# Per-slot completion semaphores for the staged stores of projected Q/K content and V to DRAM scratch, and the waits on them in both phases

A Trainium2 kernel in raw Bass, reviewed for correctness before it was run.

## The reference

~~~python
import numpy as np
import jax
import jax.numpy as jnp
def _softmax(x, axis=-1):
    return jax.nn.softmax(x, axis=axis)
def _gelu(x):
    return jax.nn.gelu(x, approximate=True)
def _silu(x):
    return jax.nn.silu(x)
def _sigmoid(x):
    return jax.nn.sigmoid(x)
def _layernorm(x, axis=-1, eps=1e-05):
    m = jnp.mean(x, axis=axis, keepdims=True)
    v = jnp.var(x, axis=axis, keepdims=True)
    return (x - m) / jnp.sqrt(v + eps)
def _scatter_add(tgt, idx, src, axis=0):
    return tgt.at[idx].add(src)
def _segment_sum(src, seg, n):
    return jax.ops.segment_sum(src, seg, n)
kernel_name = 'mk_recurrent_d1_jaxref_r8_95ae8a'
def setup_inputs(seed: int=0):
    np.random.seed(seed)
    _w = jnp.asarray
    def _L0_attn_setup():
        import jax, jax.numpy as jnp
        import numpy as np
        D_MODEL, N_HEADS, LATENT, ROPE = (512, 128, 64, 64)
        HEAD_DIM = D_MODEL // N_HEADS
        B, S = (2, 128)
        key = jax.random.key(seed)
        ks = jax.random.split(key, 9)
        def w(k, i, o):
            return jax.random.normal(k, (i, o), dtype=jnp.float32) * (1.0 / np.sqrt(i))
        return {'x': jax.random.normal(ks[0], (B, S, D_MODEL), dtype=jnp.float32), 'Wq_down': w(ks[1], D_MODEL, LATENT), 'Wq_up': w(ks[2], LATENT, N_HEADS * HEAD_DIM), 'Wq_rope': w(ks[3], D_MODEL, N_HEADS * ROPE), 'Wkv_down': w(ks[4], D_MODEL, LATENT), 'Wk_up': w(ks[5], LATENT, N_HEADS * HEAD_DIM), 'Wv_up': w(ks[6], LATENT, N_HEADS * HEAD_DIM), 'Wk_rope': w(ks[7], D_MODEL, ROPE), 'Wo': w(ks[8], N_HEADS * HEAD_DIM, D_MODEL)}
    _L0_attn_in = _L0_attn_setup()
    def _L0_ffn_setup():
        import jax, jax.numpy as jnp
        import numpy as np
        LORA_SCALING = 1.0 / 2.0
        def _qlora_linear(x, wq, A, B):
            w = jnp.tile(wq, (1, 4))
            base = x @ w.T
            lora = x @ A.T @ B.T
            return base + lora * LORA_SCALING
        key = jax.random.key(seed)
        ks = jax.random.split(key, 10)
        d, h, r = (512, 1376, 2)
        return {'x': jax.random.normal(ks[0], (16, 1, d), dtype=jnp.float32), 'w1q': jax.random.normal(ks[1], (h, d // 4), dtype=jnp.float32) * 0.02, 'a1': jax.random.normal(ks[2], (r, d), dtype=jnp.float32) * 0.02, 'b1': jax.random.normal(ks[3], (h, r), dtype=jnp.float32) * 0.02, 'w3q': jax.random.normal(ks[4], (h, d // 4), dtype=jnp.float32) * 0.02, 'a3': jax.random.normal(ks[5], (r, d), dtype=jnp.float32) * 0.02, 'b3': jax.random.normal(ks[6], (h, r), dtype=jnp.float32) * 0.02, 'w2q': jax.random.normal(ks[7], (d, h // 4), dtype=jnp.float32) * 0.02, 'a2': jax.random.normal(ks[8], (r, h), dtype=jnp.float32) * 0.02, 'b2': jax.random.normal(ks[9], (d, r), dtype=jnp.float32) * 0.02}
    _L0_ffn_in = _L0_ffn_setup()
    _d = {'L0_attn_x': _L0_attn_in['x'], 'L0_attn_Wq_down': _L0_attn_in['Wq_down'], 'L0_attn_Wq_up': _L0_attn_in['Wq_up'], 'L0_attn_Wq_rope': _L0_attn_in['Wq_rope'], 'L0_attn_Wkv_down': _L0_attn_in['Wkv_down'], 'L0_attn_Wk_up': _L0_attn_in['Wk_up'], 'L0_attn_Wv_up': _L0_attn_in['Wv_up'], 'L0_attn_Wk_rope': _L0_attn_in['Wk_rope'], 'L0_attn_Wo': _L0_attn_in['Wo'], 'L0_ffn_w1q': _L0_ffn_in['w1q'], 'L0_ffn_a1': _L0_ffn_in['a1'], 'L0_ffn_b1': _L0_ffn_in['b1'], 'L0_ffn_w3q': _L0_ffn_in['w3q'], 'L0_ffn_a3': _L0_ffn_in['a3'], 'L0_ffn_b3': _L0_ffn_in['b3'], 'L0_ffn_w2q': _L0_ffn_in['w2q'], 'L0_ffn_a2': _L0_ffn_in['a2'], 'L0_ffn_b2': _L0_ffn_in['b2']}
    _x0 = _d['L0_attn_x']
    _d['L0_attn_x'] = jax.random.normal(jax.random.fold_in(jax.random.key(seed), 1), (8, 256, 512), dtype=_x0.dtype)
    del _x0
    return _d
def reference(L0_attn_x, L0_attn_Wq_down, L0_attn_Wq_up, L0_attn_Wq_rope, L0_attn_Wkv_down, L0_attn_Wk_up, L0_attn_Wv_up, L0_attn_Wk_rope, L0_attn_Wo, L0_ffn_w1q, L0_ffn_a1, L0_ffn_b1, L0_ffn_w3q, L0_ffn_a3, L0_ffn_b3, L0_ffn_w2q, L0_ffn_a2, L0_ffn_b2):
    def _L0_attn_ref(x, Wq_down, Wq_up, Wq_rope, Wkv_down, Wk_up, Wv_up, Wk_rope, Wo):
        import jax, jax.numpy as jnp
        import numpy as np
        D_MODEL, N_HEADS, LATENT, ROPE = (512, 128, 64, 64)
        HEAD_DIM = D_MODEL // N_HEADS
        B, S = (2, 128)
        b, s, _ = x.shape
        c_q = x @ Wq_down
        c_kv = x @ Wkv_down
        q_c = (c_q @ Wq_up).reshape(b, s, N_HEADS, HEAD_DIM)
        q_r = (x @ Wq_rope).reshape(b, s, N_HEADS, ROPE)
        k_c = (c_kv @ Wk_up).reshape(b, s, N_HEADS, HEAD_DIM)
        v_c = (c_kv @ Wv_up).reshape(b, s, N_HEADS, HEAD_DIM)
        k_r = x @ Wk_rope
        scale = jnp.asarray((HEAD_DIM + ROPE) ** 0.5, x.dtype)
        scores = (jnp.einsum('bqhd,bkhd->bhqk', q_c, k_c) + jnp.einsum('bqhd,bkd->bhqk', q_r, k_r)) / scale
        attn = jax.nn.softmax(scores, axis=-1)
        out = jnp.einsum('bhqk,bkhd->bqhd', attn, v_c)
        out = out.reshape(b, s, N_HEADS * HEAD_DIM)
        return out @ Wo
    def _L0_ffn_ref(x, w1q, a1, b1, w3q, a3, b3, w2q, a2, b2):
        import jax, jax.numpy as jnp
        import numpy as np
        LORA_SCALING = 1.0 / 2.0
        def _qlora_linear(x, wq, A, B):
            w = jnp.tile(wq, (1, 4))
            base = x @ w.T
            lora = x @ A.T @ B.T
            return base + lora * LORA_SCALING
        gate = jax.nn.silu(_qlora_linear(x, w1q, a1, b1))
        up = _qlora_linear(x, w3q, a3, b3)
        return _qlora_linear(gate * up, w2q, a2, b2)
    x = L0_attn_x
    xn = _layernorm(x, axis=-1)
    s = _L0_attn_ref(xn, L0_attn_Wq_down, L0_attn_Wq_up, L0_attn_Wq_rope, L0_attn_Wkv_down, L0_attn_Wk_up, L0_attn_Wv_up, L0_attn_Wk_rope, L0_attn_Wo)
    g = _silu(_L0_ffn_ref(xn, L0_ffn_w1q, L0_ffn_a1, L0_ffn_b1, L0_ffn_w3q, L0_ffn_a3, L0_ffn_b3, L0_ffn_w2q, L0_ffn_a2, L0_ffn_b2))
    x = x + s * g
    return x
_drawn_inputs = setup_inputs
def setup_inputs(seed=0):
    import zlib
    import numpy as np
    out = dict(_drawn_inputs(seed))
    spreads = {}
    factors = {}
    for name, (base, spread) in spreads.items():
        noise = np.random.default_rng([zlib.crc32(name.encode()), seed]).standard_normal(out[name].shape)
        drawn = base * np.exp(spread * noise) if base else spread * noise
        out[name] = jnp.asarray(drawn.astype(out[name].dtype))
    for name, factor in factors.items():
        out[name] = (out[name] * factor).astype(out[name].dtype)
    return out
~~~

## The kernel before

This version failed with a semaphore race:

~~~text
SemaphoreRace: Activation (I-262) waits for semaphore $102 c_stored >= 16, which can be met by SP (I-72) (incremented it to 16) and also by SP (I-82) (incremented it to 96): on hardware the wait may pass after either.
~~~

Parts that the change does not touch are left out, as marked.

~~~python
import concourse.bass as bass
from concourse import mybir
from contextlib import ExitStack
F32 = mybir.dt.float32
F32R = mybir.dt.float32r
ALU = mybir.AluOpType
ACT = mybir.ActivationFunctionType
AX = mybir.AxisListType
B, S, D = 8, 256, 512
T = B * S
H, HD, LAT, ROPE = 128, 4, 64, 64
KD = D // 128
GH, SH = 16, 4
G, NS = H // GH, GH // SH
PH = 2
G2 = H // (PH * NS)
NBP = B // 2
NT = G2 * NBP
SCALE = float(HD + ROPE) ** -0.5
FF = 1376
RANK = 2
FB = FF // 4
FR = [128, 128, FB - 256]
CH = 512
NC = T // CH
EPS = 1e-5
def hold(eng, passed, semaphore, value):
    eng.wait_ge(semaphore, value)
    eng.sem_inc(passed, 1)
def wait(eng, semaphore, value):
    if not (isinstance(value, int) and value <= 0):
        eng.wait_ge(semaphore, value)
def over_chunks(eng, body):
    body(0)
    with eng.Fori(1, NC) as c:
        body(c)
def over_chunks_more(eng, body):
    body(0, True)
    with eng.Fori(1, NC - 1) as c:
        body(c, True)
    body(NC - 1, False)
def load_w(sp, w_stage, wq_rope, g, s, w_staged):
    sp.dma_start(w_stage[:, s % 2, :, :],
                 wq_rope[bass.ds(g // 2, 1), s].rearrange("o p (k a n) -> (o p) k a n", k=KD, a=2)
                 [:, :, bass.ds(g % 2, 1), :].rearrange("p k a n -> p k (a n)")).then_inc(w_staged[s % 2], 16)
def load_c(sp, c_dram, c_in, g, bp, c_loaded):
    for a in range(2):
        sp.dma_start(c_in[64 + 32 * a:96 + 32 * a, :],
                     c_dram[a, bass.ds(32 * g, 32), bp * CH:(bp + 1) * CH]).then_inc(c_loaded, 16)
def load_attention(sp, o_dram, dst, n, c, loaded):
    for kt in range(KD):
        sp.dma_start(dst[:, kt, :],
                     o_dram[4 * kt:4 * kt + 4, :, bass.ds(c * CH, CH)]
                     .rearrange("g (e r) n -> (g e) r n", e=PH)[:, 16 * n:16 * n + 16, :]).then_inc(loaded, 16)
def attn_ffn_layer(nc, x, wq_down, wq_up, wq_rope, wkv_down, wk_up, wv_up, wk_rope, wo,
                   w1qT, a1T, b1T, w3qT, a3T, b3T, w2qT, a2T, b2T, out):
    v_dram = nc.dram_tensor("v_scratch", [T, H * HD], F32, kind="Internal").ap()
    c_dram = nc.dram_tensor("c_scratch", [2, H * HD, T], F32, kind="Internal").ap()
    o_dram = nc.dram_tensor("o_scratch", [G2, 64, T], F32, kind="Internal").ap()
    x_tok = x.rearrange("b s d -> (b s) d").rearrange("(n p) d -> p n d", p=128)
    out_tok = out.rearrange("b s d -> (b s) d").rearrange("(n p) d -> p n d", p=128)
    top = ExitStack()
    with top:
        def sb(ctx, name, shape, dt=F32):
            return ctx.enter_context(nc.sbuf_tensor(name, shape, dt))
        def sem(name):
            return top.enter_context(nc.semaphore(name))
        xh = sb(top, "xh", [128, KD, T], F32R)
        xl = sb(top, "xl", [128, KD, T], F32R)
        passed = sem("passed")
        attn = ExitStack()
        with attn:
            kc = sb(attn, "kc", [128, T], F32R)
            krlh = sb(attn, "krlh", [128, T], F32R)
            c_in = sb(attn, "c_in", [128, CH])
            w_stage = sb(attn, "w_stage", [128, 2, KD, PH * ROPE])
            wh = sb(attn, "wh", [128, NS, KD, PH * ROPE], F32R)
            wl = sb(attn, "wl", [128, NS, KD, PH * ROPE], F32R)
            ident = sb(attn, "ident", [128, 128])
            probs = sb(attn, "probs", [128, NS, 2, 2, PH * S])
            v_stored = sem("v_stored")
            c_stored = sem("c_stored")
            c_loaded = sem("c_loaded")
            ct_hi = sem("ct_hi")
            ct_lo = sem("ct_lo")
            ct_copy = sem("ct_copy")
            w_staged = [sem(f"w_staged{s}") for s in range(2)]
            w_hi = sem("w_hi")
            w_ready = sem("w_ready")
            project_inputs(nc, sb, sem, passed, x_tok, wq_down, wkv_down, wk_rope, wv_up, wq_up, wk_up, v_dram, c_dram,
                           xh, xl, kc, krlh, c_in, ident, w_stage, wh, wl, wq_rope, w_staged, w_hi, w_ready, probs,
                           v_stored, c_stored, c_loaded, ct_hi, ct_lo, ct_copy)
            attention(nc, sb, sem, passed, xh, xl, kc, krlh, c_in, probs, w_stage, wh, wl, wq_rope, w_staged, w_hi,
                      w_ready, ident, v_dram, c_dram, o_dram, v_stored, c_stored, c_loaded, ct_hi, ct_lo, ct_copy)
        finish(nc, sb, sem, passed, x_tok, xh, xl, o_dram, wo, w1qT, a1T, b1T, w3qT, a3T, b3T, w2qT, a2T, b2T,
               out_tok)
def project_inputs(nc, sb, sem, passed, x_tok, wq_down, wkv_down, wk_rope, wv_up, wq_up, wk_up, v_dram, c_dram,
                   xh, xl, kc, krlh, c_in, ident, w_stage, wh, wl, wq_rope, w_staged, w_hi, w_ready, probs,
                   v_stored, c_stored, c_loaded, ct_hi, ct_lo, ct_copy):
    NTL = CH // 128
    NE = 3 * NTL
    NST = 6
    krh = kc[0:64, :]
    x_in = probs[:, :, :, :, :].rearrange("p a b c n -> p (a b c n)").rearrange("p (t d) -> p t d", d=D)
    ctx = ExitStack()
    with ctx:
        xn = sb(ctx, "xn", [128, NTL, D])
        stats = sb(ctx, "stats", [128, T // 128, 6])
        mv = sb(ctx, "mv", [128, T // 128, 2])
        var = sb(ctx, "var", [128, T // 128])
        std = sb(ctx, "std", [128, T // 128])
        rs = sb(ctx, "rs", [128, 4, T // 128])
        ws = sb(ctx, "ws", [128, KD, 256])
        wsh = sb(ctx, "wsh", [128, KD, 256], F32R)
        wsl = sb(ctx, "wsl", [128, KD, 256], F32R)
        uph = sb(ctx, "uph", [128, 3, D], F32R)
        upl = sb(ctx, "upl", [128, 3, D], F32R)
        cs = sb(ctx, "cs", [128, 2, CH], F32R)
        stage = sb(ctx, "stage", [128, NST, CH])
        up_raw = stage[:, 0:3, :]
        tp = [ctx.enter_context(nc.psum_tensor(f"tp{i}", [128, 512], F32)) for i in range(2)]
        cp = ctx.enter_context(nc.psum_tensor("cp", [128, CH], F32))
        kp = ctx.enter_context(nc.psum_tensor("kp", [128, CH], F32))
        ev = [ctx.enter_context(nc.psum_tensor(f"ev{i}", [128, 512], F32)) for i in range(4)]
        x_loaded = [sem(f"x_loaded{i}") for i in range(NTL + NC - 1)]
        small_loaded = sem("small_loaded")
        up_loaded = sem("up_loaded")
        zeroed = sem("zeroed")
        ident_ready = sem("ident_ready")
        ws_hi = sem("ws_hi")
# ... lines 131 to 149 left out
            return t[:, a, :].rearrange("p (g s j r) -> p g s j r", g=G, s=NS, j=2)[:, :, :, j, :]
        def by_group(t, a, j):
            return t[:, a, :].rearrange("p (g j s r) -> p g j s r", g=G, s=NS, j=2)[:, :, j, :, :]
        block = ctx.enter_context(nc.Block())
        @block.sync
        def _(sp):
            for i in range(NTL):
                sp.dma_start(x_in[:, i, :], x_tok[:, i, :]).then_inc(x_loaded[i], 16)
            sp.dma_start(ws[:, :, 0:64], wq_down.rearrange("(k p) n -> p k n", p=128)).then_inc(small_loaded, 16)
            sp.dma_start(ws[:, :, 64:128], wkv_down.rearrange("(k p) n -> p k n", p=128)).then_inc(small_loaded, 16)
            sp.dma_start(ws[:, :, 128:192], wk_rope.rearrange("(k p) n -> p k n", p=128)).then_inc(small_loaded, 16)
            sp.dma_start(ws[:, :, 192:256], wk_rope.rearrange("(k p) n -> p k n", p=128)).then_inc(small_loaded, 16)
            sp.dma_start(x_in[:, NTL:2 * NTL, :], x_tok[:, NTL:2 * NTL, :]).then_inc(x_loaded[NTL], 16)
            for a, w_up in enumerate((wq_up, wk_up, wv_up)):
                for lo in (0, 64):
                    sp.dma_start(up_raw[lo:lo + 64, a, :], w_up).then_inc(up_loaded, 16)
            for c in range(2, NC):
                sp.dma_start(x_in[:, c * NTL:(c + 1) * NTL, :],
                             x_tok[:, c * NTL:(c + 1) * NTL, :]).then_inc(x_loaded[NTL + c - 1], 16)
            for s in range(2):
                load_w(sp, w_stage, wq_rope, 0, s, w_staged)
            for c in range(NC):
                for n in range(NE):
                    sp.wait_ge(st_ready, c * NE + n + 1)
                    i = n % NTL
                    tile = stage[:, (c * NE + n) % NST, :]
                    if n < 2 * NTL:
                        sp.dma_start(c_dram[n // NTL, 128 * i:128 * i + 128, c * CH:(c + 1) * CH],
                                     tile).then_inc(c_stored, 16)
                    else:
                        sp.dma_start(v_dram[c * CH + 128 * i:c * CH + 128 * i + 128, :], tile).then_inc(v_stored, 16)
                if c < 2:
                    sp.wait_ge(w_ready, c + 1)
                    load_w(sp, w_stage, wq_rope, 0, c + 2, w_staged)
                if c == 0:
                    sp.wait_ge(c_stored, 16 * 2 * NTL)
                    load_c(sp, c_dram, c_in, 0, 0, c_loaded)
        @block.gpsimd
        def _(pool):
            nc.gpsimd.memset(ident[:, :], 0.0).then_inc(zeroed, 1)
            pool.wait_ge(zeroed, 1)
            nc.gpsimd.affine_select(out=ident[:, :], in_=ident[:, :], compare_op=ALU.not_equal, fill=1.0,
                                    base=0, pattern=[[-1, 128]], channel_multiplier=1).then_inc(ident_ready, 1)
            pool.wait_ge(ident_ready, 1)
            pool.wait_ge(ws_hi, 1)
            nc.gpsimd.tensor_tensor(wsl[:, :, :], ws[:, :, :], wsh[:, :, :], ALU.subtract).then_inc(ws_ready, 1)
            pool.wait_ge(up_hi, 5)
            for a in range(2):
                for j in range(2):
                    nc.gpsimd.tensor_tensor(by_group(upl, a, j), by_launch(up_raw, a, j), by_group(uph, a, j),
                                            ALU.subtract).then_inc(up_lo, 1)
            nc.gpsimd.tensor_tensor(upl[:, 2, :], up_raw[:, 2, :], uph[:, 2, :], ALU.subtract).then_inc(up_lo, 1)
            pool.wait_ge(up_lo, 5)
            for s in range(NS):
                pool.wait_ge(w_staged[s % 2], 16 * (s // 2 + 1))
                nc.gpsimd.tensor_copy(wh[:, s], w_stage[:, s % 2]).then_inc(w_hi, 1)
                pool.wait_ge(w_hi, s + 1)
                nc.gpsimd.tensor_tensor(wl[:, s], w_stage[:, s % 2], wh[:, s], ALU.subtract).then_inc(w_ready, 1)
            pool.wait_ge(w_ready, NS)
            pool.wait_ge(ct_hi, 1)
            c = kc[64:128, :].rearrange("p (i n) -> p i n", i=4)
            for i in (1, 3):
                nc.gpsimd.tensor_copy(c[:, i, :], c[:, 0, :]).then_inc(ct_copy, 1)
            pool.wait_ge(ct_copy, 2)
        @block.scalar
        def _(act):
            def hi_transposed(c, i):
                act.wait_ge(transposed, c * NTL + i + 1)
                nc.scalar.activation(xh[:, :, c * CH + i * 128:c * CH + i * 128 + 128],
                                     tp[i % 2][:, :].rearrange("p (k n) -> p k n", k=KD),
                                     ACT.Copy).then_inc(xh_done, 1)
            def root(c):
                ts = slice(c * NTL, (c + 1) * NTL)
                act.wait_ge(var_ready, c + 1)
                nc.scalar.activation(std[:, ts], var[:, ts], ACT.Sqrt).then_inc(std_ready, 1)
            def chunk(c):
                xs = slice(c * CH, (c + 1) * CH)
                act.wait_ge(c_done, c + 1)
                wait(act, ev_done, c * NE)
                nc.scalar.activation(cs[0:64, 0, :], cp[0:64, :], ACT.Copy).then_inc(c_hi, 1)
                nc.scalar.activation(cs[64:128, 1, :], cp[64:128, :], ACT.Copy).then_inc(c_hi, 1)
                act.wait_ge(kr_done, c + 1)
                nc.scalar.activation(krh[:, xs], kp[0:64, :], ACT.Copy).then_inc(krh_done, 1)
                nc.scalar.activation(krlh[64:128, xs], kp[64:128, :], ACT.Copy).then_inc(krh_done, 1)
                for n in range(NE):
                    if n % 2 == 0 and n < 2 * NTL and c + 1 < NC:
                        hi_transposed(c + 1, n // 2)
                    u = c * NE + n
                    act.wait_ge(ev_done, u + 1)
                    if u >= NST:
                        tile_stored(act, u - NST)
                    nc.scalar.activation(stage[:, u % NST, :], ev[n % 4][:, :], ACT.Copy).then_inc(st_ready, 1)
            def tile_stored(eng, u):
                c, n = u // NE, u % NE
                if n < 2 * NTL:
                    eng.wait_ge(c_stored, 16 * (c * 2 * NTL + n + 1))
                else:
                    eng.wait_ge(v_stored, 16 * (c * NTL + n - 2 * NTL + 1))
            root(0)
            act.wait_ge(small_loaded, 64)
            nc.scalar.activation(wsh[:, :, :], ws[:, :, :], ACT.Copy).then_inc(ws_hi, 1)
            for i in range(NTL):
                hi_transposed(0, i)
            act.wait_ge(up_loaded, 96)
            for a in range(2):
                for j in range(2):
                    nc.scalar.activation(by_group(uph, a, j), by_launch(up_raw, a, j), ACT.Copy).then_inc(up_hi, 1)
            nc.scalar.activation(uph[:, 2, :], up_raw[:, 2, :], ACT.Copy).then_inc(up_hi, 1)
            root(1)
            for c in range(NC):
                chunk(c)
                if c + 2 < NC:
                    root(c + 2)
            act.wait_ge(c_loaded, 32)
            nc.scalar.activation(kc[64:128, 0:CH], c_in[64:128, :], ACT.Copy).then_inc(ct_hi, 1)
        @block.vector
        def _(dve):
            steps = [0]
            def link(ins):
                steps[0] += 1
                ins.then_inc(dve_step, 1)
                dve.wait_ge(dve_step, steps[0])
            def statistics(c):
                lo, hi = c * NTL, (c + 1) * NTL
                ts = slice(lo, hi)
                for i in range(lo, hi):
# ... lines 276 to 322 left out
            for c in range(NC):
                chunk(c)
            dve.wait_ge(ct_hi, 1)
            nc.vector.tensor_tensor(kc[64:128, 2 * CH:3 * CH], c_in[64:128, :], kc[64:128, 0:CH],
                                    ALU.subtract).then_inc(ct_lo, 1)
        @block.tensor
        def _(pe):
            def transpose(c, i):
                pe.wait_ge(xn_ready, c * NTL + i + 1)
                wait(pe, xl_done, c * NTL + i - 1)
                for k in range(KD):
                    last = nc.tensor.transpose(tp[i % 2][:, k * 128:(k + 1) * 128],
                                               xn[:, i, k * 128:(k + 1) * 128], ident[:, :])
                last.then_inc(transposed, 1)
            def project(c, dst, lo, done):
# ... lines 338 to 342 left out
            def raise_up(c, n):
                a, i = n // NTL, slice((n % NTL) * 128, (n % NTL) * 128 + 128)
                u = c * NE + n
                wait(pe, st_ready, u - 3)
                if a == 0:
                    nc.tensor.matmul(ev[n % 4][:, :], uph[:, 0, i], cs[:, 0, :], start=True, stop=False)
                    nc.tensor.matmul(ev[n % 4][:, :], upl[0:64, 0, i], cs[0:64, 0, :],
                                     start=False, stop=True).then_inc(ev_done, 1)
                elif a == 1:
                    nc.tensor.matmul(ev[n % 4][:, :], uph[:, 1, i], cs[:, 1, :], start=True, stop=False)
                    nc.tensor.matmul(ev[n % 4][:, :], upl[64:128, 1, i], cs[64:128, 1, :],
                                     start=False, stop=True).then_inc(ev_done, 1)
                else:
                    nc.tensor.matmul(ev[n % 4][:, :], cs[:, 1, i], uph[:, 2, :], start=True, stop=False)
                    nc.tensor.matmul(ev[n % 4][:, :], cs[64:128, 1, i], upl[64:128, 2, :],
                                     start=False, stop=True).then_inc(ev_done, 1)
            pe.wait_ge(ident_ready, 1)
            for i in range(NTL):
                transpose(0, i)
            for c in range(NC):
                pe.wait_ge(xl_done, (c + 1) * NTL)
                if c == 0:
                    pe.wait_ge(ws_ready, 1)
                wait(pe, c_lo, 2 * c)
                project(c, cp, 0, c_done)
                wait(pe, krl_done, c)
                project(c, kp, 128, kr_done)
                pe.wait_ge(c_lo, 2 * c + 2)
                if c == 0:
                    pe.wait_ge(up_lo, 5)
                for n in range(NE):
                    if n % 2 == 0 and n < 2 * NTL and c + 1 < NC:
                        transpose(c + 1, n // 2)
                    raise_up(c, n)
def attention(nc, sb, sem, passed, xh, xl, kc, krlh, c_in, probs, w_stage, wh, wl, wq_rope, w_staged, w_hi,
              w_ready, ident, v_dram, c_dram, o_dram, v_stored, c_stored, c_loaded, ct_hi, ct_lo, ct_copy):
    KC = 64 + 3 * HD * PH
    STEPS = NBP * NS
    ctx = ExitStack()
    with ctx:
        slot1 = sb(ctx, "slot1", [128, NS, PH, 2, S], F32R)
        slot2 = sb(ctx, "slot2", [128, NS, PH, 2, S], F32R)
        k1 = sb(ctx, "k1", [128, NS, 2, S], F32R)
        kx = sb(ctx, "kx", [128, T], F32R)
        v_it = sb(ctx, "v_it", [128, 2, 4, PH * NS * HD])
        vx = sb(ctx, "vx", [128, NS, 4, PH, 32])
        mx = sb(ctx, "mx", [128, 2, 16])
        mrow = sb(ctx, "mrow", [16, 2, 128], F32R)
        o_sb = sb(ctx, "o_sb", [128, S])
        content = [c[64:128, :].rearrange("p (i n) -> p i n", i=4) for c in (kc, kx)]
        krh = kc[0:64, :]
        st = ctx.enter_context(nc.psum_tensor("st", [128, 2, 2, PH * S], F32))
        sx = ctx.enter_context(nc.psum_tensor("sx", [128, 2, 512], F32))
        pj = ctx.enter_context(nc.psum_tensor("pj", [128, 2 * S], F32))
        ob = ctx.enter_context(nc.psum_tensor("ob", [128, 2, S], F32))
        slot_zeroed = sem("slot_zeroed")
        k1_filled = sem("k1_filled")
        vx_filled = sem("vx_filled")
        proj_done = sem("proj_done")
        qh_done = sem("qh_done")
        ql_done = sem("ql_done")
        s2_done = sem("s2_done")
        k_ready = sem("k_ready")
        ct_in = [sem(f"ct_in{s}") for s in range(NS)]
# ... lines 407 to 418 left out
        class At:
# ... lines 420 to 425 left out
            def turn(self, k):
                return self.g * NBP + k // NS
        def groups(eng, body):
            at = At(0, True, False)
            for k in range(STEPS):
                body(at, k)
            with eng.Fori(1, G2 - 1) as g:
                at = At(g, False, False)
                for k in range(STEPS):
# ... lines 435 to 440 left out
        def _(sp):
            def load_content(at, k):
                s, u = k % NS, at.step(k)
                c = content[(k // NS) % 2]
                if at.live(k - NS):
                    hold(sp, passed, st_done, 2 * u - 6)
                else:
                    sp.wait_ge(slot_zeroed, s + 1)
                    sp.wait_ge(k1_filled, s + 1)
                if s == 0:
                    hold(sp, passed, ct_hi, at.turn(k) + 1)
                    hold(sp, passed, ct_lo, at.turn(k) + 1)
                    hold(sp, passed, ct_copy, 2 * at.turn(k) + 2)
                sp.dma_start(k1[64:KC, s, :, :].bitcast(F32),
                             c[32 + 8 * s:40 + 8 * s, 0:3, :].bitcast(F32)).then_inc(ct_in[s], 16)
                for e in range(PH):
                    r = 64 + 12 * e
                    sp.dma_start(slot1[r:r + 12, s, e, :, :].bitcast(F32),
                                 c[8 * s + 4 * e:8 * s + 4 * e + 4, 1:4, :].bitcast(F32)).then_inc(ct_in[s], 16)
            def max_rows(at, k):
                p = (k // 2) % 2
                hold(sp, passed, mrow_ready, at.g * (STEPS // 2) + k // 2 + 1)
                sp.dma_start(slot1[KC:KC + 1, 2 * p:2 * p + 2, :, :, :].bitcast(F32),
                             mrow[:, p, :].bitcast(F32)).then_inc(mrow_in[p], 16)
            def load_v(at, k):
                bp = (k // NS) % NBP
                if at.live(k - 2 * NS):
                    hold(sp, passed, vx_ready, at.step(k) - NS)
                if at.first:
                    sp.wait_ge(v_stored, 64 * (bp + 1))
                sp.dma_start(v_it[:, bp % 2, :, :],
                             v_dram[bp * CH:(bp + 1) * CH, bass.ds(at.g * (PH * NS * HD), PH * NS * HD)]
                             .rearrange("(n p) d -> p n d", p=128)).then_inc(v_loaded, 16)
            def next_content(at, k):
                bp = (k // NS + 1) % NBP
                if at.first and bp:
                    sp.wait_ge(c_stored, 128 * (bp + 1))
                load_c(sp, c_dram, c_in, at.g if bp else at.g + 1, bp, c_loaded)
            def store_o(at, k):
                bp = (k // NS) % NBP
                g = at.g if k >= 0 else at.g - 1
                hold(sp, passed, o_evac, at.turn(k) + 1)
                for h in range(2):
                    b = 2 * bp + h
                    sp.dma_start(o_dram[bass.ds(g, 1), :, b * S:(b + 1) * S].rearrange("a p n -> (a p) n"),
                                 o_sb[64 * h:64 * h + 64, :]).then_inc(o_stored, 16)
            def stage_w(g, s, ready):
                hold(sp, passed, w_ready, ready)
                load_w(sp, w_stage, wq_rope, g, s, w_staged)
            def body(at, k):
                if k % 2 and at.live(k - 3):
                    max_rows(at, k - 3)
                if at.live(k) and k < STEPS:
                    load_content(at, k)
                    if k % NS == 0:
                        load_v(at, k)
                        if at.live(k + NS):
                            next_content(at, k)
                if k % NS == 2 and at.live(k - 7):
                    store_o(at, k - 7)
                if not at.last:
                    if k in (1, 2):
                        stage_w(at.g + 1, k - 1, NS * at.g + k + 2)
                    if k in (14, 15):
                        stage_w(at.g + 1, k - 12, NS * at.g + k - 9)
# ... lines 506 to 508 left out
        def _(pool):
            def body(at, k):
                s, u = k % NS, at.step(k)
                if at.live(k) and k < STEPS:
                    bp = k // NS
                    if at.live(k - NS):
                        hold(pool, passed, st_done, 2 * u - 6)
                    nc.gpsimd.tensor_copy(k1[0:64, s, :, :].rearrange("p a n -> p (a n)"),
                                          krh[:, bp * CH:(bp + 1) * CH]).then_inc(k_ready, 1)
                    if s == 2 and at.live(k + 2):
                        hold(pool, passed, k_ready, u + 1)
                        copies(k // NS + 1, at.turn(k) + 1)
                        hold(pool, passed, ct_copy, 2 * at.turn(k) + 4)
                if at.live(k - 4) and k - 4 < STEPS:
                    kk = k - 4
# ... lines 524 to 537 left out
            def copies(parity, t):
                c = content[parity % 2]
                hold(pool, passed, ct_hi, t + 1)
                for i in (1, 3):
                    nc.gpsimd.tensor_copy(c[:, i, :], c[:, 0, :]).then_inc(ct_copy, 1)
            def refill(g, s):
                hold(pool, passed, w_hi, g * NS + s + 1)
                nc.gpsimd.tensor_tensor(wl[:, s], w_stage[:, s % 2], wh[:, s], ALU.subtract).then_inc(w_ready, 1)
            for s in range(NS):
                nc.gpsimd.memset(k1[64:96, s].bitcast(F32), -1.0).then_inc(k1_filled, 1)
# ... lines 548 to 550 left out
        def _(act):
            def content_hi(parity, t):
                act.wait_ge(c_loaded, 32 * (t + 1))
                nc.scalar.activation(content[parity % 2][:, 0, :], c_in[64:128, :], ACT.Copy).then_inc(ct_hi, 1)
            def body(at, k):
                s = k % NS
# ... lines 557 to 594 left out
        def _(dve):
            def content_lo(parity, t):
                c = content[parity % 2]
                dve.wait_ge(ct_hi, t + 1)
                nc.vector.tensor_tensor(c[:, 2, :], c_in[64:128, :], c[:, 0, :], ALU.subtract).then_inc(ct_lo, 1)
            def maxima(at, k, half):
                p, i = (k // 2) % 2, k % 2
                dve.wait_ge(smax_done, 2 * at.step(k) + half + 1)
                lo = 8 * i + 4 * half
                nc.vector.tensor_reduce(mx[:, p, lo:lo + 4], sx[:, :, :].rearrange("p a (b k) -> p (a b) k", b=2),
                                        axis=AX.X, op=ALU.max).then_inc(red_done, 1)
            def body(at, k):
                if at.live(k - 2) and k - 2 < STEPS:
# ... lines 608 to 628 left out
        def _(pe):
# ... lines 630 to 647 left out
            def transpose_maxima(at, k):
                pe.wait_ge(red_done, 2 * at.step(k) + 4)
                nc.tensor.transpose(sx[0:16, 0, 0:128], mx[:, (k // 2) % 2, :], ident[:, :]).then_inc(mt_done, 1)
            def scores(at, k, kt):
                s, v = k % NS, at.step(k)
# ... lines 653 to 666 left out
            def row_scores(at, k, half):
# ... lines 668 to 670 left out
                if not half:
                    pe.wait_ge(qh_done, 2 * v + 2)
                    pe.wait_ge(ct_in[s], 48 * (at.turn(k) + 1))
                    pe.wait_ge(k_ready, v + 1)
                    m = k + 1 if k % 2 == 0 else k
                    if at.live(m - 3):
                        pe.wait_ge(mrow_ready, at.g * (STEPS // 2) + (m - 3) // 2 + 1)
# ... lines 678 to 683 left out
            def project(at, k):
                s, v = k % NS, at.step(k)
                ts = slice((k // NS) * CH, (k // NS + 1) * CH)
                pe.wait_ge(w_ready, NS * at.g + s + 1)
                if at.live(k - 1):
                    pe.wait_ge(ql_done, 2 * v)
# ... lines 690 to 714 left out
def finish(nc, sb, sem, passed, x_tok, xh, xl, o_dram, wo, w1qT, a1T, b1T, w3qT, a3T, b3T, w2qT, a2T, b2T, out_tok):
    ctx = ExitStack()
    with ctx:
        NR = len(FR)
# ... lines 719 to 735 left out
        setup_ffn(nc, sb, sem, passed, xh, xl, wo, w1qT, a1T, b1T, w3qT, a3T, b3T, w2qT, a2T, b2T,
                  w13h, w13l, w2h, w2l, woh, wol, b13, lr, sh, sl, a2, b2, o_dram, num, den, num_loaded, den_loaded, recip)
        ffn_and_output(nc, sb, sem, passed, x_tok, xh, xl, o_dram, w13h, w13l, w2h, w2l, woh, wol, b13, lr, sh, sl,
                       a2, b2, num, den, num_loaded, den_loaded, recip, out_tok)
def setup_ffn(nc, sb, sem, passed, xh, xl, wo, w1qT, a1T, b1T, w3qT, a3T, b3T, w2qT, a2T, b2T,
              w13h, w13l, w2h, w2l, woh, wol, b13, lr, sh, sl, a2, b2, o_dram, num, den, num_loaded, den_loaded, recip):
    NR = len(FR)
    FH = FF // 2
    ctx = ExitStack()
    with ctx:
# ... lines 746 to 756 left out
        sump = [ctx.enter_context(nc.psum_tensor(f"sump{i}", [128, CH], F32)) for i in range(2)]
        lp = [ctx.enter_context(nc.psum_tensor(f"lp{i}", [96, CH], F32)) for i in range(2)]
# ... lines 759 to 780 left out
        def _(sp):
# ... lines 782 to 788 left out
            sp.dma_start(raw13[:, 1, :], w3qT).then_inc(loaded[1], 16)
            load_attention(sp, o_dram, den, 1, 0, den_loaded)
            sp.wait_ge(b_zero, 1)
            load_b(0)
            sp.dma_start(raw2[:, 0:2, :], w2qT[0:256, :].rearrange("(k p) n -> p k n", p=128)).then_inc(loaded[2], 16)
            sp.dma_start(raw2[0:FR[2], 2, :], w2qT[256:FB, :]).then_inc(loaded[2], 16)
            sp.dma_start(rawo[:, :, :], wo.rearrange("(k p) n -> p k n", p=128)).then_inc(loaded[2], 16)
            load_attention(sp, o_dram, num, 0, 0, num_loaded)
            sp.wait_ge(zeroed, 2)
            for r in range(NR):
# ... lines 799 to 910 left out
def ffn_and_output(nc, sb, sem, passed, x_tok, xh, xl, o_dram, w13h, w13l, w2h, w2l, woh, wol, b13, lr, sh, sl,
                   a2, b2, num, den, num_loaded, den_loaded, recip, out_tok):
    NR = len(FR)
    NI = CH // 128
    MT = NR * 4
    ctx = ExitStack()
    with ctx:
# ... lines 918 to 926 left out
        gp = [ctx.enter_context(nc.psum_tensor(f"gp{i}", [128, CH], F32)) for i in range(2)]
        up = [ctx.enter_context(nc.psum_tensor(f"up{i}", [128, CH], F32)) for i in range(2)]
        zp = ctx.enter_context(nc.psum_tensor("zp", [128, CH], F32))
        yp = [ctx.enter_context(nc.psum_tensor("yp", [128, D], F32)), zp]
        ap = [ctx.enter_context(nc.psum_tensor(f"ap{i}", [128, D], F32)) for i in range(2)]
# ... lines 932 to 948 left out
        res_done = sem("res_done")
        stored = [sem(f"stored{i}") for i in range(2)]
        block = ctx.enter_context(nc.Block())
        @block.sync
        def _(sp):
            def chunk(c, more):
# ... lines 955 to 960 left out
                if more:
                    hold(sp, passed, ol_done, (c + 1) * KD)
                    load_attention(sp, o_dram, den, 1, c + 1, den_loaded)
                    load_attention(sp, o_dram, num, 0, c + 1, num_loaded)
                for i in range(NI):
                    hold(sp, passed, res_done, c * NI + i + 1)
                    sp.dma_start(out_tok[:, bass.ds(c * NI + i, 1), :].rearrange("p a d -> p (a d)"),
                                 res[:, i % 2, :]).then_inc(stored[i % 2], 16)
                    if i + 2 < NI:
                        load_xt(i + 2)
            over_chunks_more(sp, chunk)
            for i in range(2):
                sp.wait_ge(stored[i], 16 * NC * NI // 2)
        @block.gpsimd
        def _(pool):
# ... lines 976 to 997 left out
        def _(act):
            def chunk(c):
                for m in range(MT):
# ... lines 1001 to 1003 left out
                    if m >= 2:
                        act.wait_ge(hid_done, c * MT + m - 1)
                    else:
                        wait(act, hid_done, c * MT)
                    nc.scalar.activation(gate[0:n, m % 2, :], gp[m % 2][0:n, :], ACT.Silu).then_inc(silu_done, 1)
# ... lines 1009 to 1018 left out
                for i in range(NI):
                    act.wait_ge(y_done, c * NI + i + 1)
                    if i >= 2:
                        act.wait_ge(prod_done, c * NI + i - 1)
                    else:
                        wait(act, prod_done, c * NI)
                    nc.scalar.activation(gt[:, i % 2, :], yp[i % 2][:, :], ACT.Silu).then_inc(g_done, 1)
            over_chunks(act, chunk)
        @block.vector
        def _(dve):
# ... lines 1029 to 1033 left out
            def chunk(c, more):
                for m in range(MT):
# ... lines 1036 to 1039 left out
                    if j == 0:
                        wait(dve, zmm_done, c * NR + max(r - 1, 0))
                    nc.vector.tensor_tensor(hid[0:n, r % 2, j, :], up[m % 2][0:n, :], gate[0:n, m % 2, :],
                                            ALU.mult).then_inc(hid_done, 1)
                    if j == 1 and r > 0:
                        lo_part(c, r - 1)
                    if j >= 1:
                        dve.wait_ge(hid_done, c * MT + m + 1)
                        step = (c * NR + r) * 3 + j
                        if j > 1:
                            dve.wait_ge(hs_step, step - 1)
                        else:
                            wait(dve, hl_done, c * NR + r)
                        src = hid[0:n, r % 2, 0, :] if j == 1 else hsum[0:n, (j - 1) % 2, :]
                        nc.vector.tensor_tensor(hsum[0:n, j % 2, :], src, hid[0:n, r % 2, j, :], ALU.add).then_inc(hs_step, 1)
                    if m == MT - 1:
# ... lines 1056 to 1060 left out
                for i in range(NI):
# ... lines 1062 to 1067 left out
                    if i < 2:
                        wait(dve, stored[i % 2], 16 * (c * (NI // 2)))
                    else:
                        dve.wait_ge(stored[i % 2], 16 * (c * (NI // 2) + 1))
                    nc.vector.tensor_tensor(res[:, i % 2, :], ap[i % 2][:, :], gt[:, i % 2, :],
                                            ALU.mult).then_inc(prod_done, 1)
            over_chunks_more(dve, chunk)
        @block.tensor
        def _(pe):
            def chunk(c):
# ... lines 1078 to 1087 left out
                def attn_out(i):
                    if i >= 2:
                        pe.wait_ge(prod_done, c * NI + i - 1)
                    else:
                        wait(pe, prod_done, c * NI)
                    for k in range(KD):
# ... lines 1094 to 1097 left out
                for m in range(MT):
# ... lines 1099 to 1101 left out
                    for w, (dst, done) in enumerate(((gp, gate_done), (up, up_done))):
                        if m >= 2:
                            pe.wait_ge(hid_done, c * MT + m - 1)
                        else:
                            wait(pe, hid_done, c * MT)
                        nc.tensor.matmul(dst[m % 2][0:n, :], w13h[:, w, lo:lo + n], sh[:, cs], start=True, stop=False)
# ... lines 1108 to 1119 left out
                for i in range(NI):
                    ts = slice(i * 128, (i + 1) * 128)
                    if i >= 2:
                        pe.wait_ge(g_done, c * NI + i - 1)
                    else:
                        wait(pe, g_done, c * NI)
                    for r in range(NR):
# ... lines 1127 to 1134 left out
_INS = ["x", "Wq_down", "Wq_up", "Wq_rope", "Wkv_down", "Wk_up", "Wv_up", "Wk_rope", "Wo"]
_FFN = ["w1q", "a1", "b1", "w3q", "a3", "b3", "w2q", "a2", "b2"]
def kernel(**inputs):
# ... lines 1138 to 1143 left out
    def give(name, a):
        a = _np.ascontiguousarray(a)
        arrays[name] = a
        args[name] = nc.dram_tensor(name, a.shape, _mybir.dt.from_np(a.dtype), kind="ExternalInput").ap()
# ... lines 1148 to 1157 left out
    out = nc.dram_tensor("out_dram", shape, _mybir.dt.float32, kind="ExternalOutput").ap()
# ... lines 1159 to 1166 left out
~~~

## The change

The input phase evacuates 48 projected tiles through a six-slot SBUF ring and stores them to `c_dram` and `v_dram`. The change replaces the two semaphores counting stores by kind with six, one per ring slot, so each semaphore has at most one store in flight. Activation waits on the slot it is about to overwrite. A helper, `tiles_stored`, turns a range of tile numbers into per-slot waits for the queue that reads the scratch back.

~~~diff
--- before.py
+++ after.py
@@ -22,8 +22,10 @@
 FB = FF // 4
 FR = [128, 128, FB - 256]
 CH = 512
 NC = T // CH
+NE = 12
+NST = 6
 EPS = 1e-5
 def hold(eng, passed, semaphore, value):
     eng.wait_ge(semaphore, value)
     eng.sem_inc(passed, 1)
@@ -42,8 +44,13 @@
 def load_w(sp, w_stage, wq_rope, g, s, w_staged):
     sp.dma_start(w_stage[:, s % 2, :, :],
                  wq_rope[bass.ds(g // 2, 1), s].rearrange("o p (k a n) -> (o p) k a n", k=KD, a=2)
                  [:, :, bass.ds(g % 2, 1), :].rearrange("p k a n -> p k (a n)")).then_inc(w_staged[s % 2], 16)
+def tiles_stored(eng, stored, tiles):
+    for i in range(NST):
+        uses = [u // NST + 1 for u in tiles if u % NST == i]
+        if uses:
+            eng.wait_ge(stored[i], 16 * max(uses))
 def load_c(sp, c_dram, c_in, g, bp, c_loaded):
     for a in range(2):
         sp.dma_start(c_in[64 + 32 * a:96 + 32 * a, :],
                      c_dram[a, bass.ds(32 * g, 32), bp * CH:(bp + 1) * CH]).then_inc(c_loaded, 16)
@@ -77,10 +84,9 @@
             wh = sb(attn, "wh", [128, NS, KD, PH * ROPE], F32R)
             wl = sb(attn, "wl", [128, NS, KD, PH * ROPE], F32R)
             ident = sb(attn, "ident", [128, 128])
             probs = sb(attn, "probs", [128, NS, 2, 2, PH * S])
-            v_stored = sem("v_stored")
-            c_stored = sem("c_stored")
+            stored = [sem(f"tile_stored{i}") for i in range(NST)]
             c_loaded = sem("c_loaded")
             ct_hi = sem("ct_hi")
             ct_lo = sem("ct_lo")
             ct_copy = sem("ct_copy")
@@ -88,19 +94,17 @@
             w_hi = sem("w_hi")
             w_ready = sem("w_ready")
             project_inputs(nc, sb, sem, passed, x_tok, wq_down, wkv_down, wk_rope, wv_up, wq_up, wk_up, v_dram, c_dram,
                            xh, xl, kc, krlh, c_in, ident, w_stage, wh, wl, wq_rope, w_staged, w_hi, w_ready, probs,
-                           v_stored, c_stored, c_loaded, ct_hi, ct_lo, ct_copy)
+                           stored, c_loaded, ct_hi, ct_lo, ct_copy)
             attention(nc, sb, sem, passed, xh, xl, kc, krlh, c_in, probs, w_stage, wh, wl, wq_rope, w_staged, w_hi,
-                      w_ready, ident, v_dram, c_dram, o_dram, v_stored, c_stored, c_loaded, ct_hi, ct_lo, ct_copy)
+                      w_ready, ident, v_dram, c_dram, o_dram, stored, c_loaded, ct_hi, ct_lo, ct_copy)
         finish(nc, sb, sem, passed, x_tok, xh, xl, o_dram, wo, w1qT, a1T, b1T, w3qT, a3T, b3T, w2qT, a2T, b2T,
                out_tok)
 def project_inputs(nc, sb, sem, passed, x_tok, wq_down, wkv_down, wk_rope, wv_up, wq_up, wk_up, v_dram, c_dram,
                    xh, xl, kc, krlh, c_in, ident, w_stage, wh, wl, wq_rope, w_staged, w_hi, w_ready, probs,
-                   v_stored, c_stored, c_loaded, ct_hi, ct_lo, ct_copy):
+                   stored, c_loaded, ct_hi, ct_lo, ct_copy):
     NTL = CH // 128
-    NE = 3 * NTL
-    NST = 6
     krh = kc[0:64, :]
     x_in = probs[:, :, :, :, :].rearrange("p a b c n -> p (a b c n)").rearrange("p (t d) -> p t d", d=D)
     ctx = ExitStack()
     with ctx:
@@ -174,16 +178,17 @@
                     i = n % NTL
                     tile = stage[:, (c * NE + n) % NST, :]
                     if n < 2 * NTL:
                         sp.dma_start(c_dram[n // NTL, 128 * i:128 * i + 128, c * CH:(c + 1) * CH],
-                                     tile).then_inc(c_stored, 16)
+                                     tile).then_inc(stored[(c * NE + n) % NST], 16)
                     else:
-                        sp.dma_start(v_dram[c * CH + 128 * i:c * CH + 128 * i + 128, :], tile).then_inc(v_stored, 16)
+                        sp.dma_start(v_dram[c * CH + 128 * i:c * CH + 128 * i + 128, :],
+                                     tile).then_inc(stored[(c * NE + n) % NST], 16)
                 if c < 2:
                     sp.wait_ge(w_ready, c + 1)
                     load_w(sp, w_stage, wq_rope, 0, c + 2, w_staged)
                 if c == 0:
-                    sp.wait_ge(c_stored, 16 * 2 * NTL)
+                    tiles_stored(sp, stored, range(2 * NTL))
                     load_c(sp, c_dram, c_in, 0, 0, c_loaded)
         @block.gpsimd
         def _(pool):
             nc.gpsimd.memset(ident[:, :], 0.0).then_inc(zeroed, 1)
@@ -236,16 +241,10 @@
                         hi_transposed(c + 1, n // 2)
                     u = c * NE + n
                     act.wait_ge(ev_done, u + 1)
                     if u >= NST:
-                        tile_stored(act, u - NST)
+                        act.wait_ge(stored[u % NST], 16 * (u // NST))
                     nc.scalar.activation(stage[:, u % NST, :], ev[n % 4][:, :], ACT.Copy).then_inc(st_ready, 1)
-            def tile_stored(eng, u):
-                c, n = u // NE, u % NE
-                if n < 2 * NTL:
-                    eng.wait_ge(c_stored, 16 * (c * 2 * NTL + n + 1))
-                else:
-                    eng.wait_ge(v_stored, 16 * (c * NTL + n - 2 * NTL + 1))
             root(0)
             act.wait_ge(small_loaded, 64)
             nc.scalar.activation(wsh[:, :, :], ws[:, :, :], ACT.Copy).then_inc(ws_hi, 1)
             for i in range(NTL):
@@ -374,9 +373,9 @@
                     if n % 2 == 0 and n < 2 * NTL and c + 1 < NC:
                         transpose(c + 1, n // 2)
                     raise_up(c, n)
 def attention(nc, sb, sem, passed, xh, xl, kc, krlh, c_in, probs, w_stage, wh, wl, wq_rope, w_staged, w_hi,
-              w_ready, ident, v_dram, c_dram, o_dram, v_stored, c_stored, c_loaded, ct_hi, ct_lo, ct_copy):
+              w_ready, ident, v_dram, c_dram, o_dram, stored, c_loaded, ct_hi, ct_lo, ct_copy):
     KC = 64 + 3 * HD * PH
     STEPS = NBP * NS
     ctx = ExitStack()
     with ctx:
@@ -466,16 +465,16 @@
                 bp = (k // NS) % NBP
                 if at.live(k - 2 * NS):
                     hold(sp, passed, vx_ready, at.step(k) - NS)
                 if at.first:
-                    sp.wait_ge(v_stored, 64 * (bp + 1))
+                    tiles_stored(sp, stored, range(NE * bp + 8, NE * bp + NE))
                 sp.dma_start(v_it[:, bp % 2, :, :],
                              v_dram[bp * CH:(bp + 1) * CH, bass.ds(at.g * (PH * NS * HD), PH * NS * HD)]
                              .rearrange("(n p) d -> p n d", p=128)).then_inc(v_loaded, 16)
             def next_content(at, k):
                 bp = (k // NS + 1) % NBP
                 if at.first and bp:
-                    sp.wait_ge(c_stored, 128 * (bp + 1))
+                    tiles_stored(sp, stored, range(NE * bp, NE * bp + 8))
                 load_c(sp, c_dram, c_in, at.g if bp else at.g + 1, bp, c_loaded)
             def store_o(at, k):
                 bp = (k // NS) % NBP
                 g = at.g if k >= 0 else at.g - 1
~~~

## The check

The check is the build for the chip, then a run in the instruction-level simulator with its race detector on. The run must end, and the outputs must be finite and agree with the reference within bounds. The ways it can end:

A. it passes
B. a data race: two accesses to the same memory (SBUF, PSUM or DRAM) that nothing orders, a PSUM bank conflict among them
C. a semaphore race: a wait that different increments can meet, or an increment or clear that is not ordered with a wait and can change what the wait sees
D. deadlock or hang: instructions wait on each other for ever, whether the build finds the cycle, the simulator stops, or the run times out
E. NaN or inf turns up in an output or on the way
F. wrong values: finite, but they differ from the reference by more than the check allows
G. a read of memory that was never written or still holds another tile's data, or an access out of bounds
H. the build refuses the kernel: no space, an operand or instruction that the hardware rules do not allow, or a check of the builder such as low-precision accumulation
I. the chip stops the program with an error

## The review, before the run

**Ring order.** Store u increments `stored[u % 6]` by 16. Before rewriting the slot, Activation runs `act.wait_ge(stored[u % NST], 16 * (u // NST))`: u=6 needs 16 on slot 0, and u=47 needs 112 on slot 5. SP issues store u only after `st_ready` reaches u+1. Store u therefore finishes before store u+6 is issued, leaving one store in flight per semaphore. This follows the rule of one semaphore per in-flight slot in the Trainium skill (page "DMA: Bandwidth & Descriptors"). The reported ambiguity is gone.

**Late waits on a higher count.** After chunk 0, `tiles_stored(sp, stored, range(2 * NTL))` asks 32 on slots 0 and 1 and 16 on slots 2 to 5. Slot 2 may already have store 8 in flight. Store 8 was issued after store 2 completed, through Activation and `st_ready`, so the increments are ordered. Safe.

**Counts in attention.**
- V for bp=0 is tiles 8..11, slots 2..5 at 32. For bp=3 it is tiles 44..47 at 128. Each slot gets 8 stores, 128 in all, so these are reachable.
- Content for bp=1 is tiles 12..19: slots 0 and 1 at 64, the rest at 48. Correct.
- Chunk 0's content was awaited in the first phase, and later groups inherit the first group's waits.

**Deadlock.** SP stops on `w_ready` after chunks 0 and 1. Pool produces that from `up_lo` and `w_staged`, neither of which needs later stores. No cycle seen.

**Names and numerics.** `NE = 12` equals 3*NTL. `tile_stored{i}` does not collide with `stored{i}` in the last phase. Four extra semaphores look affordable. Arithmetic and layouts are unchanged.

**`up_raw` aliasing slots 0..2.** PE waits `up_lo` 5 before the first `raise_up`, and Activation follows `ev_done`. Safe.

**Least trusted: `stage` after the input phase ends.** `stage` lives in the input phase's `ctx`, so its bytes return to the allocator when that phase exits. Activation's last waits cover stores up to u=41 only. Stores 42..47, one per slot, are awaited by nobody in that phase; SP issues them and falls out of its block.

Offsets from the common base, assuming stack allocation:
- Input phase: xn 8 KiB, small statistics 0.875, ws/wsh/wsl 12, uph/upl 12, cs 4. So `stage` spans 36.875 to 48.875 KiB.
- Attention: slot1 0–16, slot2 16–32, `k1` 32–40, `kx` 40–48, `v_it` 48–49.

`k1[:, 2]` is 36–38 KiB and overlaps stage slot 0 at 36.875–38.875, which store 42 reads on all 128 partitions. Pool opens attention with `nc.gpsimd.memset(k1[64:96, s].bitcast(F32), -1.0)` and shows no wait before it. `kx` overlays slots 1 to 5, and the first `v_it` load overlays slot 5 (tile 47).

The first calls of `tiles_stored` that cover tiles 42..47 are those at bp=3, much later and on SP only. An engine barrier at block exit does not complete these SP stores; the same skill page makes the completion semaphore the ordering a kernel has. In time the stores are probably finished, but no visible line orders them. The earlier run stopped at the first ring wait, so it says nothing about this place. A wait for all six slots at 128 at the end of SP's input block, or `stage` in the outer scope, would close it.

**Second doubt.** `v_loaded` is one semaphore over two `v_it` buffers. SP can issue turn t+1's load before the consumer's wait for turn t is ordered, since `vx_ready` is held only against turn t-1. This is the same class of fault as the one just fixed, but later in the run, and the waiting lines are not shown.

Chances: A 0.31, B 0.44, C 0.14, D 0.03, E 0.01, F 0.03, G 0.02, H 0.01, I 0.01.

Forecast: B

## The result

The version failed with a data race.

~~~text
RaceCondition: Single-core race (core 0)
WRITE(k1) without proper synchronization with prior op READ(stage) that updates tile_stored0 to 128, but this WRITE only waited on tile_stored0 >= 112. The prior op is SDMA packets on HWDGE queue of SP (qSPDynamicHW) engines 0,1,2,3,4,5,6,7,8,9,10,11,12,13,14,15 (#65 on engine 0).
Prior Instruction I-168 :  SP DMACopy wait:S[st_ready]>=43 out=[dt.float32@c_scratch_set+1574400:[[2048, 128], [1, 512]]] in=[dt.float32@stage_set:[[3072, 128], [1, 512]]] queue=qSPDynamicHW mode=Copy oob_is_err=True cce_op=AluOpType.bypass single_packet=False ant_dge_precooked=True  update:S[tile_stored0]+=16
Current Instruction I-1807 :  PL Memset out=[dt.float32@k1_set+132096:[[2048, 32], [1, 512]]] mode=Const constant=3212836864  update:S[k1_filled]++1
~~~

## The repair

A later version passed the same check. Against the failing version:

~~~diff
--- before.py
+++ after.py
@@ -79,54 +79,54 @@
         with attn:
             kc = sb(attn, "kc", [128, T], F32R)
             krlh = sb(attn, "krlh", [128, T], F32R)
             c_in = sb(attn, "c_in", [128, CH])
             w_stage = sb(attn, "w_stage", [128, 2, KD, PH * ROPE])
             wh = sb(attn, "wh", [128, NS, KD, PH * ROPE], F32R)
             wl = sb(attn, "wl", [128, NS, KD, PH * ROPE], F32R)
             ident = sb(attn, "ident", [128, 128])
             probs = sb(attn, "probs", [128, NS, 2, 2, PH * S])
+            stage = sb(attn, "stage", [128, NST, CH])
             stored = [sem(f"tile_stored{i}") for i in range(NST)]
             c_loaded = sem("c_loaded")
             ct_hi = sem("ct_hi")
             ct_lo = sem("ct_lo")
             ct_copy = sem("ct_copy")
             w_staged = [sem(f"w_staged{s}") for s in range(2)]
             w_hi = sem("w_hi")
             w_ready = sem("w_ready")
             project_inputs(nc, sb, sem, passed, x_tok, wq_down, wkv_down, wk_rope, wv_up, wq_up, wk_up, v_dram, c_dram,
-                           xh, xl, kc, krlh, c_in, ident, w_stage, wh, wl, wq_rope, w_staged, w_hi, w_ready, probs,
+                           xh, xl, kc, krlh, c_in, ident, w_stage, wh, wl, wq_rope, w_staged, w_hi, w_ready, probs, stage,
                            stored, c_loaded, ct_hi, ct_lo, ct_copy)
             attention(nc, sb, sem, passed, xh, xl, kc, krlh, c_in, probs, w_stage, wh, wl, wq_rope, w_staged, w_hi,
                       w_ready, ident, v_dram, c_dram, o_dram, stored, c_loaded, ct_hi, ct_lo, ct_copy)
         finish(nc, sb, sem, passed, x_tok, xh, xl, o_dram, wo, w1qT, a1T, b1T, w3qT, a3T, b3T, w2qT, a2T, b2T,
                out_tok)
 def project_inputs(nc, sb, sem, passed, x_tok, wq_down, wkv_down, wk_rope, wv_up, wq_up, wk_up, v_dram, c_dram,
-                   xh, xl, kc, krlh, c_in, ident, w_stage, wh, wl, wq_rope, w_staged, w_hi, w_ready, probs,
+                   xh, xl, kc, krlh, c_in, ident, w_stage, wh, wl, wq_rope, w_staged, w_hi, w_ready, probs, stage,
                    stored, c_loaded, ct_hi, ct_lo, ct_copy):
     NTL = CH // 128
     krh = kc[0:64, :]
     x_in = probs[:, :, :, :, :].rearrange("p a b c n -> p (a b c n)").rearrange("p (t d) -> p t d", d=D)
     ctx = ExitStack()
     with ctx:
         xn = sb(ctx, "xn", [128, NTL, D])
         stats = sb(ctx, "stats", [128, T // 128, 6])
         mv = sb(ctx, "mv", [128, T // 128, 2])
         var = sb(ctx, "var", [128, T // 128])
         std = sb(ctx, "std", [128, T // 128])
         rs = sb(ctx, "rs", [128, 4, T // 128])
         ws = sb(ctx, "ws", [128, KD, 256])
         wsh = sb(ctx, "wsh", [128, KD, 256], F32R)
         wsl = sb(ctx, "wsl", [128, KD, 256], F32R)
         uph = sb(ctx, "uph", [128, 3, D], F32R)
         upl = sb(ctx, "upl", [128, 3, D], F32R)
         cs = sb(ctx, "cs", [128, 2, CH], F32R)
-        stage = sb(ctx, "stage", [128, NST, CH])
         up_raw = stage[:, 0:3, :]
         tp = [ctx.enter_context(nc.psum_tensor(f"tp{i}", [128, 512], F32)) for i in range(2)]
         cp = ctx.enter_context(nc.psum_tensor("cp", [128, CH], F32))
         kp = ctx.enter_context(nc.psum_tensor("kp", [128, CH], F32))
         ev = [ctx.enter_context(nc.psum_tensor(f"ev{i}", [128, 512], F32)) for i in range(4)]
         x_loaded = [sem(f"x_loaded{i}") for i in range(NTL + NC - 1)]
         small_loaded = sem("small_loaded")
         up_loaded = sem("up_loaded")
         zeroed = sem("zeroed")
~~~

## Which parts matter

Each of these was run through the same check:

- only the part of the repair at lines 88 to 88 (from `stored = [sem(f"tile_stored{i}") for i in range(NST)]`) of the failing version: was refused by the build ("ValueError: Tensor name 'stage' already used (TensorDebugInfo(tensor_name='stage', format='NHC', shape=VecI64([128, 6, 512]))) /   line 1160, in kernel: attn_ffn_layer(nc, a["in_x"], a["in_Wq_down"], a["in_Wq_up"], a["in_Wq_rope"], a["in_Wkv_down"], /   line 97, in attn_ffn_layer: project_inputs(nc, sb, sem, passed, x_tok, wq_down, wkv_down, wk_rope, wv_up, wq_up, wk_up, v_dram, c_dram,")
- the repair without its part at lines 123 to 123 (from `stage = sb(ctx, "stage", [128, NST, CH])`) of the failing version: was refused by the build ("ValueError: Tensor name 'stage' already used (TensorDebugInfo(tensor_name='stage', format='NHC', shape=VecI64([128, 6, 512]))) /   line 1160, in kernel: attn_ffn_layer(nc, a["in_x"], a["in_Wq_down"], a["in_Wq_up"], a["in_Wq_rope"], a["in_Wkv_down"], /   line 97, in attn_ffn_layer: project_inputs(nc, sb, sem, passed, x_tok, wq_down, wkv_down, wk_rope, wv_up, wq_up, wk_up, v_dram, c_dram,")

## Why

**The fault.** The input phase allocates the store ring in its own scope: `stage = sb(ctx, "stage", [128, NST, CH])`. Those bytes go back to the allocator when the phase ends, while the last six stores may still be reading them.

**Which store.** The prior instruction waits on `S[st_ready]>=43`. SP waits for `c * NE + n + 1`, so u = 42, c = 3, n = 6. The destination agrees: a = 1 and i = 2 give 512·2048 + 256·2048 + 3·512 = 1574400, as printed. Its slot is 42 % 6 = 0. Stores 0, 6, …, 42 are eight, so this one takes `tile_stored0` to 128.

**Which write.** Rows of `k1` hold 4·2·256 = 2048 elements. The offset 132096 is 64·2048 + 1024, which is partition 64 and s = 2. That is the third trip of `nc.gpsimd.memset(k1[64:96, s].bitcast(F32), -1.0)`, and the constant 3212836864 is -1.0.

**Why they meet.** Counted from the common base:
- Before `stage` lie xn 8 KiB, small statistics 0.875, ws/wsh/wsl 12, uph/upl 12 and cs 4. Slot 0 is therefore 36.875–38.875 KiB.
- slot1 and slot2 take 0–32 KiB, so `k1` with s = 2 is 36–38 KiB.

The memsets for s = 0 and 1 end at 36 KiB and miss the ring. The third is the first to hit it, which matches the report.

**Why 112.** Activation's last wait on slot 0 is at u = 42: `act.wait_ge(stored[u % NST], 16 * (u // NST))`, that is 112, which covers store 36. One visible path takes that knowledge to Pool: Activation raises `ct_hi` after its chunks, and Pool runs `pool.wait_ge(ct_hi, 1)` at the end of the input block. No printed line before the memset waits for 128. The first `tiles_stored` call that does is the bp = 3 content call for tiles 36..43, on SP, inside attention.

**The repair.** It declares `stage` in the `attn` scope, next to `probs`, and removes it from `ctx`. `k1`, `kx` and `v_it` can no longer receive its bytes. This is a cure, because the overlap itself is gone. The missing wait becomes harmless during attention. Before `attn` closes, SP has waited for stores 42..47: slots 0 and 1 at 128 for content, slots 2 to 5 at 128 for V, both at bp = 3. The price is 12 KiB per partition held through attention.

**Which lines matter.** The two partial runs were both refused because the name `stage` was declared twice. They show that declaration and removal belong together, but neither reached the race detector. The extra parameter and argument only carry the tensor. The six per-slot semaphores are untouched by the repair; the version with them passed, so they stand.

**Not settled.** The same arithmetic puts `k1` s = 3 over slots 0 and 1, `kx` over slots 1 to 5, and `v_it` over slot 5. The tool stopped at one pair, so no run shows those as races. Before the change `stage` had the same scope and the end of SP's block had no wait for the last stores, so the hazard was probably there already, hidden behind the semaphore race; that was not run. A wait for all six slots at 128 at the end of the input phase would be an alternative without the extra SBUF (not run). Placed on SP alone, it also needs block exit to order Pool behind SP, which nothing printed shows.

## On a chip

It could do harm: if the memset overtook store 42, -1.0 would reach `c_dram` from partitions 64–95 of that tile, in up to 288 of its 512 columns (36.875 to 38 KiB), and spoil K content for those among the last 512 tokens. Nothing in the kernel would report it. The Trainium skill ("DMA: Bandwidth & Descriptors") states that a DMA's data is known to have moved only at its full completion count, and the code has no wait for that count here. Whether the timing ever lets the memset arrive first is not shown.

## The review in hindsight

The review forecast B and named the very pair: "`k1[:, 2]` is 36–38 KiB and overlaps stage slot 0 at 36.875–38.875, which store 42 reads on all 128 partitions."

Two steps decided it. It asked which stores the ring waits leave unawaited and found that Activation covers "stores up to u=41 only". Then it laid both phases' tensors out from one base and looked for what falls on the ring. It assumed stack allocation and said so; the report prints no base addresses, but the pair it names agrees with that layout. It also saw that the later `tiles_stored` waits sit on SP and come too late for Pool's memset. Of its two proposed cures, "`stage` in the outer scope" is the one that was run, and it passed.

Its second doubt, one `v_loaded` over two `v_it` buffers, was not a fault for the checker. The repaired version leaves that code alone and passes. The lines that would have settled it are left out above.

## What to carry to other kernels

A wait made before a slot is rewritten asks for the slot's previous transfer, so such waits do not ask for the last transfer on each slot: with the six slots here, the final six stores. When a phase ends and its scope frees the ring, lay the next phase's tensors over the same bytes and find each engine or queue that writes them, and whether that writer is ordered behind the full completion count. Two repairs to consider are keeping the ring allocated until a wait covers the last round, as the passing version does, and adding that wait; with either, check that whatever next writes the bytes is ordered behind the wait, not merely that some engine makes it. A fix for one reported race says nothing about code the checker had not yet reached.
